# A change to a kernel

A Trainium2 kernel in raw Bass. Each change is traced through the code before it is run; then its result is given, and at the end why.

## The inputs

From the reference program:

~~~python
kernel_name = 'mk_gnn_ffn_d1_gnn_r32_88c1e4'
~~~

The reference program's inputs, by name, type and shape:

~~~text
x: float32 [3125, 256]
src: int32 [53125]
dst: int32 [53125]
L0_gnn_weight: float32 [256, 256]
L0_gnn_bias: float32 [256]
L0_ffn_U_i: float32 [256, 256]
L0_ffn_V_i: float32 [256, 256]
L0_ffn_b_i: float32 [256]
L0_ffn_U_f: float32 [256, 256]
L0_ffn_V_f: float32 [256, 256]
L0_ffn_b_f: float32 [256]
L0_ffn_U_c: float32 [256, 256]
L0_ffn_V_c: float32 [256, 256]
L0_ffn_b_c: float32 [256]
L0_ffn_U_o: float32 [256, 256]
L0_ffn_V_o: float32 [256, 256]
L0_ffn_b_o: float32 [256]
~~~

## The kernel

This version passes the check below. Parts that the changes do not touch are left out, as marked.

~~~python
from contextlib import ExitStack
import concourse.bass as bass
from concourse import mybir
F32 = mybir.dt.float32
I32 = mybir.dt.int32
U32 = mybir.dt.uint32
F16 = mybir.dt.float16
ALU = mybir.AluOpType
ACT = mybir.ActivationFunctionType
AX_X = mybir.AxisListType.X
P = 128
EPS = 1e-5
NODE_BLOCK = 125
RUN = 5
WINDOWS = 25
# ... lines 16 to 22 stand in the diff
def kernel_body(nc, x, src, dst, dst_src, w_gnn, b_gnn, U_i, V_i, b_i, U_c, V_c, b_c, U_o, V_o, b_o, out):
    N, D = x.shape
    E = src.shape[0]
    H = U_i.shape[1]
    DH = D // P
    HH = H // P
    CHUNKS = N // STEPS
    NB = NODE_BLOCK
    BLOCKS = N // NB
    GROUPS_S = STEPS // RUN
    ROWS = NB // RUN
    EDGE_ROWS = 125
    EDGE_COLS = E // EDGE_ROWS
# ... lines 36 to 38 left out
    WIN_ROWS = CHUNKS
# ... lines 40 to 43 left out
    MT = 3 * HH
    G_RUN = 8
    X_CHUNK = 5
    COLS = [(0, (CHUNKS + 1) // 2), ((CHUNKS + 1) // 2, CHUNKS)]
# ... lines 48 to 53 left out
    ORDER_S = [(FIRST_GROUP + g) % GROUPS_S for g in range(GROUPS_S)]
    ORDER = [RUN * k + s for s in ORDER_S for k in range(RUN)]
    with ExitStack() as ctx:
# ... lines 57 to 75 left out
        before = early(EDGE_ROWS, NW)
# ... lines 77 to 108 left out
        c_st = sb("c_st", [P, RUN + 1, HH, CHUNKS])
# ... lines 110 to 134 left out
        open_f = sb("open_f", [1, 1])
        open_i = sb("open_i", [1, 1], I32)
# ... lines 137 to 145 left out
        V16 = sb("V16", [P, 2, HH, 3 * H], F16)
# ... lines 147 to 152 left out
        h16 = sb("h16", [P, 2, HH, CHUNKS], F16)
# ... lines 154 to 163 left out
        TB = 2
# ... lines 165 to 170 left out
        def whole(t, m):
            return t[:, :, :, :].rearrange("p q m k -> p (q m k)")[:, 0:m * CHUNKS].rearrange("p (m k) -> p m k", m=m)
        gate_w, ig_w, hc_w, tc_w = whole(gate, MT), whole(ig, HH), whole(hc, HH), whole(tc, HH)
        gap = sb("gap", [P, 2, HH, CHUNKS - 1])
        near = sb("near", [P, 1])
        far_f = sb("far_f", [1, 1])
        far_i = sb("far_i", [1, 1], I32)
        bank = [ps(f"bank{i}", [P, 512]) for i in range(8)]
# ... lines 179 to 185 stand in the diff
        ps_out = bank[2:5]
        ps_one = bank[5]
        EDGES_FIRST = 4
        def edges_at(a, b):
            to, at_col = (bank[2 + a], b) if b < EDGES_FIRST else (bank[7], a)
            return to[:, at_col * WIN_ROWS:(at_col + 1) * WIN_ROWS]
        x_in = [sem(f"x_in{c}") for c in range(BLOCKS // X_CHUNK)]
# ... lines 193 to 210 left out
        covered_ps = sem("covered_ps")
# ... lines 212 to 226 left out
        root_ready = sem("root_ready")
# ... lines 228 to 240 left out
        counted = sem("counted")
        sum_ps = sem("sum_ps")
        x1_ready = sem("x1_ready")
# ... lines 244 to 249 left out
        gx_ready = sem("gx_ready")
        bits_early = sem("bits_early")
        e_start = sem("e_start")
        e_seed = sem("e_seed")
        e_ps = sem("e_ps")
        e_gate = sem("e_gate")
        e_hc = sem("e_hc")
        e_ig = sem("e_ig")
        e_c = sem("e_c")
        e_tc = sem("e_tc")
        e_hi = sem("e_hi")
# ... lines 261 to 271 left out
        bits_set = sem("bits_set")
# ... lines 273 to 298 left out
        def ends_round(t):
            return slot_of(t) == STEPS - 1 and t < DONE
        def c_before(t):
            return C_START if slot_of(t) == 0 else slot_of(t) % RUN
        def c_after(t):
            return C_START if ends_round(t) else (slot_of(t) + 1) % RUN
# ... lines 305 to 315 left out
        def out_at(t):
            g, k = divmod(t - LAST_ROUND - RUN - 1, RUN)
            blocks = [RUN * k + g] if t > LAST_ROUND + RUN and t <= DONE else []
            if t == DONE:
                blocks += [RUN * k + GROUPS_S - 1 for k in range(RUN)]
# ... lines 321 to 329 stand in the diff
        UNITS = MT // 2
        OUT_ENDS = (4, 8, 12, 16, 19, 22, 25)
        OUT_STARTS = (0,) + OUT_ENDS[:-1]
        def out_group(w):
# ... lines 334 to 347 stand in the diff
                one(i * 2 + 1, 1)
                one(i * 2 + 2, 0)
            one(EDGE_COLS - 2, 1)
            one(EDGE_COLS - 1, 0)
        uv_parts = [(n, u, w, w16) for u, (w, w16) in enumerate(((U_sb, U16), (V_sb, V16))) for n in range(3)]
# ... lines 353 to 364 left out
        def _(sp):
# ... lines 366 to 380 left out
            for g in range(GROUPS_S):
                sp.wait_ge(x1_ready, RUN * (g + 1))
# ... lines 383 to 392 left out
            def general_blocks():
# ... lines 394 to 398 left out
                sp.wait_ge(x1_ready, 2 * BLOCKS)
# ... lines 400 to 411 left out
        def _(pool):
# ... lines 413 to 452 left out
            def root(turn, j):
                y, t, v = rstd[:, j:j + 1], newton[:, j:j + 1], var_eps[:, j:j + 1]
                def link(ins):
                    roots[0] += 1
# ... lines 457 to 470 stand in the diff
                else:
# ... lines 472 to 481 stand in the diff
                pool.wait_ge(h_ready[q], seen)
                pool.wait_ge(hi_ready[q], seen)
                nc.gpsimd.tensor_tensor(h16[:, 1, :, c0:c1], h[:, :, c0:c1], h16[:, 0, :, c0:c1],
                                        ALU.subtract).then_inc(lo_ready[q], 1)
            def old_part(q, h, c):
                c0, c1 = COLS[q]
                nc.gpsimd.tensor_tensor(hc[:, q, :, 0:c1 - c0], h[:, :, c0:c1], c_st[:, c, :, c0:c1], ALU.mult
                                        ).then_inc(hc_ready[q], 1)
            pool.wait_ge(e_hi, HIDDEN)
            for t in range(HIDDEN + 1, DONE + 1):
                n = t - HIDDEN
                if t <= ROUGH:
# ... lines 494 to 497 left out
                    if t == ROUGH:
                        pool.sem_inc(lo_ready[0], n)
                        pool.sem_inc(lo_ready[1], n)
# ... lines 501 to 507 left out
            def general_block(j):
# ... lines 509 to 511 left out
                def one(e, b):
                    turn = e + j * EDGE_COLS
                    if not isinstance(e, int) or turn >= 2:
                        pool.wait_ge(g_used, turn - (0 if isinstance(e, int) and e == 0 else 1))
                        pool.sem_inc(waits_passed)
                    nc.gpsimd.tensor_copy(g_src_now[:, b:b + 1], g_src[:, bass.ds(e, 1)]).then_inc(g_src_copied, 1)
                    pool.wait_ge(g_src_copied, turn + 1)
                    pool.sem_inc(waits_passed)
# ... lines 520 to 528 left out
            def run_round(done, starts):
                pool.wait_ge(start_ready, starts)
                pool.sem_inc(waits_passed)
# ... lines 532 to 546 left out
        def _(act):
# ... lines 548 to 557 left out
            def deviation(j0, j1):
                sqrts[0] += 1
                act.wait_ge(var_ready, sqrts[0])
                nc.scalar.activation(sd[:, j0:j1], var_eps[:, j0:j1], ACT.Sqrt).then_inc(sqrt_ready, 1)
            def first_norm(j):
# ... lines 563 to 565 left out
                nc.scalar.activation(z[:, j % 4, :], x_sb[:, j, :], ACT.Identity, bias=shift[:, j:j + 1],
                                     scale=rstd[:, j:j + 1]).then_inc(z_ready, 1)
            for c in range(2):
                deviation(c * X_CHUNK, (c + 1) * X_CHUNK)
            for c in range(BLOCKS // X_CHUNK):
                if c > 0 and (c + 2) * X_CHUNK <= BLOCKS:
                    deviation((c + 1) * X_CHUNK, (c + 2) * X_CHUNK)
                for j in range(c * X_CHUNK, (c + 1) * X_CHUNK + (2 if (c + 1) * X_CHUNK == BLOCKS else 0)):
                    if j == 0:
                        act.wait_ge(scales_ready, 1)
                        nc.scalar.activation(W16[:, 0, :, :],
                                             w_sb[:, 0:DH * D].rearrange("p (d h) -> p d h", d=DH), ACT.Copy,
                                             scale=w_scale[:, 0:1]).then_inc(w_hi, 1)
# ... lines 579 to 594 left out
            def gates_out(j0, j1, s, k):
# ... lines 596 to 598 left out
                n = j1 - j0
                act.wait_ge(gx_ps, tile // 2 + 1)
                for half in range(2):
# ... lines 602 to 608 stand in the diff
            def early_seed(t, m0, m1):
                if m0 == 0:
                    if t == 1:
                        act.wait_ge(bits_early, 1)
                    else:
                        act.wait_ge(e_gate, 2 * (t - 1))
                    batches = -(-RUN // TB) * ((t - 1) // RUN + 1)
                    act.wait_ge(gx_ready, MT * batches)
                else:
                    act.wait_ge(e_gate, 2 * t - 1)
                nc.scalar.activation(ps_early[:, 0:(m1 - m0) * CHUNKS].rearrange("p (m k) -> p m k", k=CHUNKS),
                                     gx[:, slot_of(t), m0:m1, :], ACT.Copy).then_inc(e_seed, 1)
            def early_gate(t, m0, m1):
                act.wait_ge(e_ps, 2 * t - (1 if m0 == 0 else 0))
                nc.scalar.activation(gate_w[:, m0:m1, :],
# ... lines 624 to 631 stand in the diff
                    w = j * WINDOWS + i
                    if j < BLOCKS and out_group(w)[2]:
                        group, last, _ = out_group(w)
                        act.wait_ge(count_ps, w + 1)
                        if i == OUT_ENDS[0] - 1 and j >= 2:
                            act.wait_ge(sum_ps, j - 1)
                        n0, n = RUN * (i - last), RUN * (last + 1)
                        nc.scalar.activation(counts[:, j % 2, :, n0:n0 + n],
                                             ps_count[group % 3][0:NB, 0:n * BLOCKS].rearrange(
                                                 "p (n s) -> p s n", n=n),
                                             ACT.Copy).then_inc(counted, 1)
                    if j in (3, 4) and i in (6, 14, 21):
# ... lines 644 to 646 left out
                        nc.scalar.activation(w16[:, 0, :, n * H:(n + 1) * H], w_from[:, :, n, :], ACT.Copy,
                                             scale=w_scale[:, 1 + u:2 + u]).then_inc(uv_hi, 1)
# ... lines 649 to 651 left out
                    t = early_turn(j, i, E_GATE)
                    if t:
                        early_gate(t, 0, 2 * HH)
                        early_seed(t, 2 * HH, MT)
                    t = early_turn(j, i, E_OUT_GATE)
                    if t:
                        early_gate(t, 2 * HH, MT)
# ... lines 659 to 668 stand in the diff
                            act.wait_ge(gx_ps, UNITS * (batch - 1))
                        nc.scalar.activation(z2T[:, batch % 2, 0, :, at_b, :],
                                             ps_zT[:, 0:DH * NB].rearrange("p (d n) -> p d n", d=DH),
                                             ACT.Copy).then_inc(z2T_hi, 1)
            assert tile == MT * len(BATCHES)
            def seed_ig(q, s):
                c0, c1 = COLS[q]
# ... lines 676 to 678 left out
            def seed_o(q, s):
                c0, c1 = COLS[q]
                n = c1 - c0
                nc.scalar.activation(ps_x[q][:, 0:HH * n].rearrange("p (m k) -> p m k", k=n),
                                     gx[:, bass.ds(s, 1), 2 * HH:MT, c0:c1], ACT.Copy).then_inc(o_seed[q], 1)
            def gate_ig(q, turn):
# ... lines 685 to 687 left out
                nc.scalar.activation(gate[:, q, 0:2 * HH, 0:n],
                                     ps_g[q][:, 0:2 * HH * n].rearrange("p (m k) -> p m k", k=n), ACT.Tanh,
                                     scale=w_unscale[:, 2:3]).then_inc(ig_gate[q], 1)
            def gate_o(q, turn):
# ... lines 692 to 694 left out
                nc.scalar.activation(gate[:, q, 2 * HH:MT, 0:n],
                                     ps_x[q][:, 0:HH * n].rearrange("p (m k) -> p m k", k=n), ACT.Tanh,
                                     scale=w_unscale[:, 2:3]).then_inc(o_gate[q], 1)
            def cell_tanh(q, turn, c, c0, c1):
                act.wait_ge(c_ready[q], turn)
                nc.scalar.activation(tc[:, q, :, 0:c1 - c0], c_st[:, c, :, c0:c1], ACT.Tanh,
                                     scale=0.5).then_inc(tc_ready[q], 1)
            act.wait_ge(bits_set, 1)
            for q in range(2):
                seed_ig(q, slot_of(HIDDEN + 1))
            for t in range(HIDDEN + 1, DONE + 1):
                n = t - HIDDEN
                def next_ig(q):
                    if t < DONE:
                        act.wait_ge(ig_gate[q], n)
                        seed_ig(q, slot_of(t + 1))
                def tanh_c(q):
                    cell_tanh(q, n, c_after(t), *cols_after(t, q))
# ... lines 713 to 737 left out
            def general_blocks():
                for j in range(BLOCKS):
                    general_block(j)
                act.wait_ge(gx_ready, MT * (len(BATCHES) + BLOCKS))
                act.wait_ge(bits_set, 2)
            def run_round(done, starts):
                def seed(q, s, turn):
                    act.wait_ge(ig_gate[q], turn - 1)
                    act.sem_inc(waits_passed)
                    seed_ig(q, s)
                    act.wait_ge(o_gate[q], turn - 1)
                    act.sem_inc(waits_passed)
# ... lines 750 to 773 left out
        def _(pe):
            pe.wait_ge(consts, 7)
            pe.wait_ge(before_ready, 1)
            for b in range(WIN_BATCHES):
                mm = nc.tensor.matmul(bank[7][0:WIN_ROWS, b:b + 1], before[:, b * WIN_ROWS:(b + 1) * WIN_ROWS],
                                      ones[0:EDGE_ROWS, 0:1], start=True, stop=True)
            mm.then_inc(before_ps, 1)
            for j in range(BLOCKS + 2):
                if j < BLOCKS:
# ... lines 783 to 785 left out
                    for d in range(DH):
                        mm = nc.tensor.transpose(bank[5 + j % 2][:, d * NB:(d + 1) * NB],
                                                 z[:, j % 4, d * P:(d + 1) * P], ident[0:NB, 0:NB])
                    mm.then_inc(zT_ps, 1)
                if j >= 2:
# ... lines 791 to 799 left out
                    for n, (d, w_part, z_part) in enumerate(parts):
                        mm = nc.tensor.matmul(bank[t % 2][0:NB, 0:D], zT[:, t % 3, z_part, d, :],
                                              W16[:, w_part, d, :], start=False, stop=(n == len(parts) - 1))
                    mm.then_inc(line_ps, 1)
            pe.wait_ge(edges_f, 1)
            for a in range(2):
                for b in range(WIN_BATCHES):
                    mm = nc.tensor.transpose(edges_at(a, b), win_edges_f[:, a, b, :], ident[0:WIN_ROWS, 0:WIN_ROWS])
            mm.then_inc(edges_ps, 1)
# ... lines 809 to 813 left out
            def turn_z2(t):
                pe.wait_ge(z2_ready, t + 1)
                if t >= 1:
                    pe.wait_ge(z2T_ready, t)
                for d in range(DH):
                    mm = nc.tensor.transpose(ps_zT[:, d * NB:(d + 1) * NB], z2[:, t % 2, d * P:(d + 1) * P],
                                             ident[0:NB, 0:NB])
                mm.then_inc(z2T_ps, 1)
            tile = 0
            def gates_x(n_blocks, buf, turned):
                nonlocal tile
# ... lines 825 to 837 stand in the diff
                    tile += 1
                mm.then_inc(gx_ps, 1)
            def early_products(t, m0, m1):
                pe.wait_ge(e_seed, 2 * t - (1 if m0 == 0 else 0))
                if m0 == 0:
                    if t == 1:
                        pe.wait_ge(e_start, 2)
                    else:
                        pe.wait_ge(e_hi, t - 1)
                for m in range(m0, m1):
                    for d in range(HH):
                        mm = nc.tensor.matmul(ps_early[:, (m - m0) * CHUNKS:(m - m0 + 1) * CHUNKS],
                                              V16[:, 0, d, m * P:(m + 1) * P], h16[:, 0, d, :], start=False,
                                              stop=(d == HH - 1), skip_group_check=True)
                mm.then_inc(e_ps, 1)
            pe.wait_ge(keys_ready, 1)
            pe.wait_ge(line_ready, BLOCKS)
            for j in range(BLOCKS + LAG):
                for i in range(WINDOWS):
                    w = j * WINDOWS + i
                    if j < BLOCKS:
                        group, pos, _ = out_group(w)
                        if w % HOT_WINDOWS == 0:
                            pe.wait_ge(hot_ready, w // HOT_WINDOWS + 1)
                        if pos == 0 and group >= 3:
                            pe.wait_ge(counted, group - 2)
# ... lines 864 to 867 left out
                    if (j, i) == (RUN + 3, WINDOWS - 1):
                        pe.wait_ge(uv_split, 6)
                        nc.tensor.matmul(ps_early[:, 0:2 * HH * CHUNKS], V16[:, 0, 0, 0:P],
                                         V16[:, 0, 0, 0:2 * HH * CHUNKS], start=True, stop=True).then_inc(bits_early, 1)
# ... lines 872 to 877 left out
                    for b, (j0, j1), u in gates_at(j, i):
                        gates_x(j1 - j0, b % 2, j1)
                    t, s = divmod(w - SUM_AFTER, WINDOWS)
                    if 0 <= t < BLOCKS:
                        if s == 0:
                            pe.wait_ge(counted, (t + 1) * len(OUT_ENDS))
                            if t >= 2:
                                pe.wait_ge(x1_ready, t - 1)
# ... lines 886 to 893 stand in the diff
            pe.wait_ge(gx_ready, MT * len(BATCHES))
            pe.wait_ge(e_gate, 2 * HIDDEN)
            pe.wait_ge(x1_ready, BLOCKS)
            for q, (c0, c1) in enumerate(COLS):
                for to, m in ((ps_g[q], 2 * HH), (ps_x[q], HH)):
                    mm = nc.tensor.matmul(to[:, 0:m * (c1 - c0)], V16[:, 0, 0, 0:P], V16[:, 0, 0, 0:m * (c1 - c0)],
                                          start=True, stop=True)
            mm.then_inc(bits_set, 1)
            def multiply(q, m0, m1, to, part, last):
                c0, c1 = COLS[q]
                n = c1 - c0
                v_part, h_part = part
                for m in range(m0, m1):
                    for d in range(HH):
                        mm = nc.tensor.matmul(
                            to[:, (m - m0) * n:(m - m0 + 1) * n], V16[:, v_part, d, m * P:(m + 1) * P],
                            h16[:, h_part, d, c0:c1], start=False,
                            stop=(last and d == HH - 1), skip_group_check=True)
                return mm
            def rough_products(q, n):
                pe.wait_ge(ig_seed[q], n)
                if n > 1:
                    pe.wait_ge(hi_ready[q], n - 1)
                multiply(q, 0, 2 * HH, ps_g[q], PRODUCTS[0], True).then_inc(ig_ps[q], 1)
                pe.wait_ge(o_seed[q], n)
                multiply(q, 2 * HH, MT, ps_x[q], PRODUCTS[0], True).then_inc(o_ps[q], 1)
            def full_products(q, turn, hi_seen, lo_seen):
                pe.wait_ge(ig_seed[q], turn)
                pe.wait_ge(hi_ready[q], hi_seen)
                for part in PRODUCTS[:2]:
                    multiply(q, 0, 2 * HH, ps_g[q], part, False)
                pe.wait_ge(o_seed[q], turn)
                for part in PRODUCTS[:2]:
                    multiply(q, 2 * HH, MT, ps_x[q], part, False)
                pe.wait_ge(lo_ready[q], lo_seen)
                multiply(q, 0, 2 * HH, ps_g[q], PRODUCTS[2], True).then_inc(ig_ps[q], 1)
                multiply(q, 2 * HH, MT, ps_x[q], PRODUCTS[2], True).then_inc(o_ps[q], 1)
            outs = [0]
            def turn_out(j, states):
# ... lines 933 to 937 left out
                if n >= len(ps_out):
                    pe.wait_ge(out_ready, n - len(ps_out) + 1)
                for d in range(HH):
                    mm = nc.tensor.transpose(
                        ps_out[n % len(ps_out)][0:NB, d * P:(d + 1) * P],
                        h_states[:, s, d, ROWS * k:ROWS * (k + 1), :].rearrange("p i r -> p (i r)"), ident[:, :])
                mm.then_inc(hT_ready, 1)
# ... lines 945 to 954 left out
            nc.tensor.matmul(ps_one[0:1, 0:1], near[:, :], ones[:, 0:1], start=True, stop=True).then_inc(near_ps, 1)
            def general_block(j):
                turn_block = BLOCKS + j
                bank_sum = ps_sum[turn_block % 2]
                pe.wait_ge(x1_ready, turn_block - 1)
                run = j // G_RUN * G_RUN
                def one(e, b):
# ... lines 962 to 968 left out
                    first, last = (isinstance(e, int) and e == v for v in (0, EDGE_COLS - 1))
                    nc.tensor.matmul(bank_sum[:, 0:D + 1], g_hot[:, b, :], g_rows[:, b, D:2 * D + 1],
                                     start=first, stop=False, skip_group_check=True)
                    nc.tensor.matmul(bank_sum[:, 0:D], g_hot[:, b, :], g_rows[:, b, 0:D],
                                     start=False, stop=last, skip_group_check=True).then_inc(g_used, 1)
# ... lines 974 to 977 left out
                turn_z2(turn_block)
                for u in range(UNITS):
                    gates_x(1, 0, turn_block + 1)
                pe.wait_ge(gx_ready, MT * (len(BATCHES) + j + 1))
            def general_blocks():
                for j in range(BLOCKS):
                    general_block(j)
                for q, (c0, c1) in enumerate(COLS):
                    for to, m in ((ps_g[q], 2 * HH), (ps_x[q], HH)):
                        mm = nc.tensor.matmul(to[:, 0:m * (c1 - c0)], V16[:, 0, 0, 0:P],
                                              V16[:, 0, 0, 0:m * (c1 - c0)], start=True, stop=True)
                mm.then_inc(bits_set, 1)
            def run_round(done, starts):
                def step(seen, turn):
                    full_products(0, turn, seen, seen)
                    full_products(1, turn, seen, turn)
                for r in range(RUN):
                    step(done + (starts + r), done + (1 + r))
# ... lines 996 to 1003 left out
        def _(dve):
# ... lines 1005 to 1013 left out
            def link(ins):
                counted_op(ins)
                settle()
# ... lines 1017 to 1187 left out
            def finish(j, turn):
                if turn == 0:
                    dve.wait_ge(unscales_ready, 1)
                dve.wait_ge(sum_ps, turn + 1)
                number = ps_sum[turn % 2][0:NB, D:D + 1]
                link(nc.vector.tensor_scalar(inv[:, :], number, 1.0, None, ALU.max))
                link(nc.vector.reciprocal(inv[:, :], inv[:, :]))
                link(nc.vector.tensor_tensor(inv[:, :], inv[:, :], w_unscale[0:NB, 0:1], ALU.mult))
                nc.vector.scalar_tensor_tensor(out=x_sb[:, j, :], in0=ps_sum[turn % 2][0:NB, 0:D], scalar=inv[:, 0:1],
                                               in1=x_sb[:, j, :], op0=ALU.mult, op1=ALU.add).then_inc(x1_ready, 1)
                dve.wait_ge(x1_ready, turn + 1)
                link(nc.vector.bn_stats(stats[:, j, :], x_sb[:, j, :]))
                link(nc.vector.bn_aggr(mv[:, j, :], stats[:, j, :]))
                link(to_root(j, j + 1))
                nc.vector.tensor_scalar(rstd[:, j:j + 1].bitcast(I32), var_eps[:, j:j + 1].bitcast(I32), -0.5,
                                        float(RSQRT_GUESS), ALU.mult, ALU.add).then_inc(guess_ready, 1)
            def second_norm(j, turn):
                dve.wait_ge(root_ready, turn + 1)
                if turn >= 2:
                    dve.wait_ge(z2T_ps, turn - 1)
                nc.vector.tensor_scalar(z2[:, turn % 2, :], x_sb[:, j, :], mv[:, j, 0:1], rstd[:, j:j + 1],
                                        ALU.subtract, ALU.mult).then_inc(z2_ready, 1)
            def second_low(turn, buf, pos):
                dve.wait_ge(z2T_hi, turn + 1)
                nc.vector.tensor_tensor(z2T[:, buf, 1, :, pos, :],
                                        ps_zT[:, 0:DH * NB].rearrange("p (d n) -> p d n", d=DH),
                                        z2T[:, buf, 0, :, pos, :], ALU.subtract).then_inc(z2T_ready, 1)
            def count_covered():
# ... lines 1216 to 1221 left out
                nc.vector.tensor_reduce(covered[:, :], inside, AX_X, ALU.add).then_inc(covered_ready, 1)
# ... lines 1223 to 1231 left out
            def one_hots(k):
# ... lines 1233 to 1235 left out
                of = [P, HOT_WINDOWS, P, 2]
                nc.vector.tensor_tensor(hots[:, k % RING, :, :, :, :].rearrange("p a h n g -> p (a h) n g"),
                                        iota[:, :, :].unsqueeze(1).to_broadcast(of),
                                        pairs.unsqueeze(2).to_broadcast(of), ALU.is_equal).then_inc(hot_ready, 1)
            def early_cell(t):
                dve.wait_ge(e_gate, 2 * t - 1)
                nc.vector.scalar_tensor_tensor(out=ig_w, in0=gate_w[:, 0:HH, :], scalar=1.0,
                                               in1=gate_w[:, HH:2 * HH, :], op0=ALU.add, op1=ALU.mult
# ... lines 1244 to 1255 stand in the diff
                    if w < NW and w % HOT_WINDOWS == 0:
# ... lines 1257 to 1273 stand in the diff
                        dve.wait_ge(uv_hi, n + 1)
                        nc.vector.scalar_tensor_tensor(out=w16[:, 1, :, m * H:(m + 1) * H], in0=w_from[:, :, m, :],
                                                       scalar=w_scale[:, 1 + u:2 + u],
                                                       in1=w16[:, 0, :, m * H:(m + 1) * H], op0=ALU.mult,
                                                       op1=ALU.subtract).then_inc(uv_split, 1)
                    if (j, i) == (RUN + 3, 0):
# ... lines 1280 to 1289 stand in the diff
            link(nc.vector.tensor_scalar(open_f[:, :], ps_one[0:1, 0:1], float(E), None, ALU.not_equal))
            link(nc.vector.tensor_copy(open_i[:, :], open_f[:, :]))
            def new_part(q, turn):
                n = COLS[q][1] - COLS[q][0]
                dve.wait_ge(hc_ready[q], turn)
                dve.wait_ge(ig_gate[q], turn)
                nc.vector.scalar_tensor_tensor(out=ig[:, q, :, 0:n], in0=gate[:, q, 0:HH, 0:n], scalar=1.0,
                                               in1=gate[:, q, HH:2 * HH, 0:n], op0=ALU.add, op1=ALU.mult
# ... lines 1298 to 1303 left out
            def state(q, to, n):
                return nc.vector.scalar_tensor_tensor(out=to, in0=gate[:, q, 2 * HH:MT, 0:n], scalar=1.0,
                                                      in1=tc[:, q, :, 0:n], op0=ALU.add, op1=ALU.mult)
            def seed_o(q, t):
                c0, c1 = COLS[q]
                n = c1 - c0
                if t > HIDDEN + 1:
                    dve.wait_ge(o_gate[q], t - 1 - HIDDEN)
                nc.vector.tensor_copy(ps_x[q][:, 0:HH * n].rearrange("p (m k) -> p m k", k=n),
                                      gx[:, slice(slot_of(t), slot_of(t) + 1), 2 * HH:MT, c0:c1]).then_inc(o_seed[q], 1)
            def state_next(q, t):
# ... lines 1315 to 1317 left out
                dve.wait_ge(tc_ready[q], t - HIDDEN)
                full_next = t >= ROUGH
                by = ROUGH - HIDDEN if t == ROUGH else 1
                if not ends_round(t):
                    state(q, h16[:, 0, :, c0:c1], n).then_inc(hi_ready[q], 1)
                    if full_next:
                        state(q, h[:, :, c0:c1], n).then_inc(h_ready[q], by)
                    return
                dve.wait_ge(o_ps[q], t - HIDDEN)
# ... lines 1327 to 1334 left out
                nc.vector.sem_inc(hi_ready[q], 1)
                if full_next and q == 0:
                    nc.vector.sem_inc(h_ready[0], by)
                elif full_next:
                    state(1, h[:, :, c0:c1], n).then_inc(h_ready[1], by)
# ... lines 1340 to 1344 left out
            def add_out(j):
# ... lines 1346 to 1348 left out
                nc.vector.scalar_tensor_tensor(out=x_sb[:, j, :], in0=ps_out[n % len(ps_out)][0:NB, 0:H], scalar=0.5,
                                               in1=x_sb[:, j, :], op0=ALU.mult, op1=ALU.add).then_inc(out_ready, 1)
            dve.wait_ge(line_stored, 16)
            dve.wait_ge(sum_ps, BLOCKS)
            link(nc.vector.memset(h_start[:, :, 0:1], 0.0))
            dve.wait_ge(bits_set, 1)
            for q in range(2):
                seed_o(q, HIDDEN + 1)
            for t in range(HIDDEN + 1, DONE + 1):
                n = t - HIDDEN
                def cell_after(q):
                    cell(q, n, c_after(t), *cols_after(t, q))
                if t <= ROUGH:
                    for q in range(2):
# ... lines 1363 to 1391 left out
            def general_block(j):
                link(nc.vector.tensor_scalar(g_rel, g_key, -float(j * P), None, ALU.add))
                def one(e, b):
                    turn = e + j * EDGE_COLS
                    if not isinstance(e, int) or turn >= 2:
                        dve.wait_ge(g_used, turn - (0 if isinstance(e, int) and e == 0 else 1))
                        dve.sem_inc(waits_passed)
# ... lines 1399 to 1405 left out
                dve.wait_ge(gx_ready, MT * (len(BATCHES) + j + 1))
# ... lines 1407 to 1426 left out
            def run_round(done, starts):
# ... lines 1428 to 1430 left out
                last = h_states[:, GROUPS_S - 1, :, :, RUN - 1]
# ... lines 1432 to 1485 left out
~~~

## The check

Each version is built for the chip and then run in the instruction-level simulator with its race detector on. The run must end, and the outputs must be finite and agree with the reference within bounds. A version can fail by a data race, a semaphore race, a deadlock, NaN or inf, wrong values, a read of memory that it has not written, or a refusal by the build. The simulator fills memory that was never written with NaN and refuses most reads of bytes that still belong to an earlier tile.

## Change 1, to the kernel above

~~~diff
--- before.py
+++ after.py
@@ -16,7 +16,7 @@
 HOT_WINDOWS = 4
 STEPS = 25
 FIRST_GROUP = 1
-HIDDEN = 15
+HIDDEN = 20
 ROUGH = 28
 STATE_TOL = 2.0 ** -18
 RSQRT_GUESS = 0x5F3759DF
@@ -179,7 +179,6 @@
         ps_count = [bank[2], bank[3], bank[4]]
         ps_sum = [bank[0], bank[1]]
         ps_zT = bank[5]
-        ps_gates = bank[6]
         ps_early = bank[7]
         ps_g = [bank[0], bank[1]]
         ps_x = [bank[6], bank[7]]
@@ -321,9 +320,18 @@
             return blocks
         OUT_ORDER = [RUN * k + s for s in range(GROUPS_S) for k in range(RUN)]
         PRODUCTS = [(0, 0), (1, 0), (0, 1)]
-        LAG = 4
+        LAG = 2
         SUM_AFTER = WINDOWS + 3
         FINISH_AT, NORM_AT, TURN_AT, HIGH_AT, LOW_AT = (17, 2), (10, 3), (8, 3), (12, 3), (1, 4)
+        LAST_AT = {FINISH_AT: ((24, 17), (25, 5), (26, 4)), NORM_AT: ((25, 1), (25, 15), (26, 9)),
+                   TURN_AT: ((25, 3), (25, 21), (26, 14)), HIGH_AT: ((25, 3), (25, 22), (26, 16)),
+                   LOW_AT: ((25, 7), (25, 23), (26, 17))}
+        def block_at(j, i, place):
+            last = LAST_AT[place]
+            if (j, i) in last:
+                return BLOCKS - len(last) + last.index((j, i))
+            b = j - place[1]
+            return b if i == place[0] and 0 <= b < BLOCKS - len(last) else None
         ROUND = 3.0 * 2.0 ** 22
         BATCHES = [(RUN * g + b, min(RUN * g + b + TB, RUN * (g + 1))) for g in range(GROUPS_S)
                    for b in range(0, RUN, TB)]
@@ -334,14 +342,37 @@
             j, i = divmod(w, WINDOWS)
             k = next(k for k, e in enumerate(OUT_ENDS) if i < e)
             return j * len(OUT_ENDS) + k, i - OUT_STARTS[k], i == OUT_ENDS[k] - 1
-        def gates_at(j, i):
+        LAST_GATES = {12: ((24, 20), (25, 1), (25, 7)), 13: ((26, 4), (26, 6), (26, 10)),
+                      14: ((26, 16), (26, 20), (26, 23))}
+        LAST_GATES_OUT = {12: ((24, 23), (25, 4), (25, 10)), 13: ((26, 6), (26, 8), (26, 14)),
+                          14: ((26, 18), (26, 21), (26, 24))}
+        def gates_at(j, i, out=False):
+            last = LAST_GATES_OUT if out else LAST_GATES
             return [(b, (j0, j1), u) for b, (j0, j1) in enumerate(BATCHES) for u in range(UNITS)
-                    if (j, i) == divmod((j1 + 2) * WINDOWS + 20 + 6 * u, WINDOWS)]
-        def early_turn(j, i, at_i, behind=0):
-            t = j - behind - 3 - RUN
-            return t if i == at_i and 1 <= t <= HIDDEN else 0
-        E_SEED, E_PRODUCTS, E_GATE, E_OUT, E_OUT_GATE, E_TANH = 1, 4, 8, 12, 15, 19
-        E_CELL, E_STATE = (21, 0), (9, 1)
+                    if (j, i) == (last[b][u] if b in last else
+                                  divmod((j1 + 2) * WINDOWS + 20 + 6 * u + (3 if out else 0), WINDOWS))]
+        E_SEED, E_PRODUCTS, E_GATE, E_OUT, E_OUT_GATE, E_TANH, E_CELL, E_STATE = 1, 4, 8, 12, 15, 19, 21, WINDOWS + 9
+        LAST_TURNS = {(16, E_STATE): (25, 0)}
+        for at_e, windows in ((E_SEED, ((25, 1), (25, 15), (26, 5), (26, 15))),
+                              (E_PRODUCTS, ((25, 4), (25, 20), (26, 8), (26, 18))),
+                              (E_GATE, ((25, 5), (25, 21), (26, 9), (26, 19))),
+                              (E_OUT, ((25, 11), (26, 3), (26, 11), (26, 21))),
+                              (E_OUT_GATE, ((25, 12), (26, 3), (26, 12), (26, 22))),
+                              (E_TANH, ((25, 13), (26, 4), (26, 13), (26, 23))),
+                              (E_CELL, ((25, 6), (25, 22), (26, 10), (26, 20))),
+                              (E_STATE, ((25, 14), (26, 5), (26, 14), (26, 24)))):
+            for n, window in enumerate(windows):
+                LAST_TURNS[17 + n, at_e] = window
+        def early_turn(j, i, part):
+            for t in range(1, HIDDEN + 1):
+                if (j, i) == LAST_TURNS.get((t, part), divmod((t + 3 + RUN) * WINDOWS + part, WINDOWS)):
+                    return t
+            return 0
+        def early_cols(t):
+            n = CHUNKS - 1 if ends_round(t) else CHUNKS
+            return slice(0, n), slice(CHUNKS - n, CHUNKS)
+        def gates_bank(unit):
+            return bank[4] if unit >= 13 * UNITS and unit < 15 * UNITS and unit % 2 == 0 else bank[6]
         def tiles_of(eng, one):
             one(0, 0)
             with eng.Fori(0, (EDGE_COLS - 3) // 2) as i:
@@ -457,14 +488,12 @@
                     ins.then_inc(root_seq, 1)
                     pool.wait_ge(root_seq, roots[0])
                 pool.wait_ge(guess_ready, turn + 1)
-                for n in range(3):
-                    link(nc.gpsimd.tensor_tensor(t, y, y, ALU.mult))
-                    link(nc.gpsimd.tensor_tensor(t, t, v, ALU.mult))
-                    link(nc.gpsimd.tensor_scalar(t, t, -0.5, 1.5, ALU.mult, ALU.add))
-                    last = nc.gpsimd.tensor_tensor(y, y, t, ALU.mult)
-                    if n < 2:
-                        link(last)
-                last.then_inc(root_ready, 1)
+                for three in (3.0, 12.0):
+                    link(nc.gpsimd.tensor_scalar(t, y, v, y, ALU.mult, ALU.mult))
+                    link(nc.gpsimd.tensor_scalar(y, t, -three, y, ALU.add, ALU.mult))
+                link(nc.gpsimd.tensor_scalar(t, y, v, y, ALU.mult, ALU.mult))
+                link(nc.gpsimd.tensor_scalar(t, t, -0.5 / 4096.0, 1.5 / 16.0, ALU.mult, ALU.add))
+                nc.gpsimd.tensor_tensor(y, y, t, ALU.mult).then_inc(root_ready, 1)
             def early_old_part(t):
                 if t == 1:
                     pool.wait_ge(e_start, 2)
@@ -472,10 +501,10 @@
                     pool.wait_ge(e_hi, t - 1)
                 nc.gpsimd.tensor_tensor(hc_w, h16[:, 0, :, :], c_st[:, c_before(t), :, :], ALU.mult).then_inc(e_hc, 1)
             weights_top(2, 1, 3)
-            for j in range(BLOCKS + LAG):
+            for j in range(2, BLOCKS + 4):
                 if 1 <= j - 3 - RUN <= HIDDEN:
                     early_old_part(j - 3 - RUN)
-                if 0 <= j - 2 < BLOCKS:
+                if j - 2 < BLOCKS:
                     root(j - 2, ORDER[j - 2])
             def low_part(q, h, seen):
                 c0, c1 = COLS[q]
@@ -602,7 +631,8 @@
                     m = tile % MT
                     nc.scalar.activation(
                         gx[:, RUN * s:RUN * (s + 1), m, ROWS * k:ROWS * (k + n)],
-                        ps_gates[:, half * TB * NB:half * TB * NB + n * NB].rearrange("p (i r) -> p r i", r=RUN),
+                        gates_bank(tile // 2)[:, half * TB * NB:half * TB * NB + n * NB].rearrange(
+                            "p (i r) -> p r i", r=RUN),
                         ACT.Identity, bias=gb[:, m // HH, m % HH:m % HH + 1],
                         scale=gx_scale[:, 0:1]).then_inc(gx_ready, 1)
                     tile += 1
@@ -624,8 +654,9 @@
                                      ps_early[:, 0:(m1 - m0) * CHUNKS].rearrange("p (m k) -> p m k", k=CHUNKS),
                                      ACT.Tanh, scale=w_unscale[:, 2:3]).then_inc(e_gate, 1)
             def early_tanh(t):
+                of, to = early_cols(t)
                 act.wait_ge(e_c, t)
-                nc.scalar.activation(tc_w, c_st[:, c_after(t), :, :], ACT.Tanh, scale=0.5).then_inc(e_tc, 1)
+                nc.scalar.activation(tc_w[:, :, of], c_st[:, c_after(t), :, to], ACT.Tanh, scale=0.5).then_inc(e_tc, 1)
             act.wait_ge(consts, 7)
             for j in range(BLOCKS + LAG):
                 for i in range(WINDOWS):
@@ -659,10 +690,10 @@
                     t = early_turn(j, i, E_TANH)
                     if t:
                         early_tanh(t)
-                    for _, (j0, j1), u in gates_at(*divmod(w - 3, WINDOWS)):
+                    for _, (j0, j1), u in gates_at(j, i, out=True):
                         gates_out(j0, j1, ORDER[j0] % RUN, ORDER[j0] // RUN)
-                    t = j - HIGH_AT[1]
-                    if i == HIGH_AT[0] and 0 <= t < BLOCKS:
+                    t = block_at(j, i, HIGH_AT)
+                    if t is not None:
                         act.wait_ge(z2T_ps, t + 1)
                         batch, at_b = (t // RUN) * 3 + t % RUN // TB, t % RUN % TB
                         if batch >= 2 and at_b == 0:
@@ -825,13 +856,16 @@
                 pe.wait_ge(z2T_ready, turned)
                 if tile == 0:
                     pe.wait_ge(uv_split, 3)
-                if tile >= 1:
-                    pe.wait_ge(gx_ready, tile)
+                at_unit = tile // 2
+                if tile >= 2:
+                    pe.wait_ge(gx_ready, tile - (2 if gates_bank(at_unit) is not gates_bank(at_unit - 1) else 0))
+                if at_unit == 13 * UNITS + 1:
+                    pe.wait_ge(counted, BLOCKS * len(OUT_ENDS))
                 parts = [(d, w_part, z_part) for w_part, z_part in PRODUCTS for d in range(DH)]
                 for half in range(2):
                     m = tile % MT
                     for n, (d, w_part, z_part) in enumerate(parts):
-                        mm = nc.tensor.matmul(ps_gates[:, half * TB * NB:half * TB * NB + n_blocks * NB],
+                        mm = nc.tensor.matmul(gates_bank(at_unit)[:, half * TB * NB:half * TB * NB + n_blocks * NB],
                                               U16[:, w_part, d, m * P:(m + 1) * P],
                                               z2T[:, buf, z_part, d, 0:n_blocks, :].rearrange("p s k -> p (s k)"),
                                               start=(n == 0), stop=(n == len(parts) - 1))
@@ -886,8 +920,9 @@
                         mm = sums(t, s)
                         if s == BLOCKS - 1:
                             mm.then_inc(sum_ps, 1)
-                    if i == TURN_AT[0] and 0 <= j - TURN_AT[1] < BLOCKS:
-                        turn_z2(j - TURN_AT[1])
+                    t = block_at(j, i, TURN_AT)
+                    if t is not None:
+                        turn_z2(t)
             pe.wait_ge(covered_ready, 1)
             nc.tensor.matmul(ps_one[0:1, 0:1], covered[:, :], ones[:, 0:1], start=True, stop=True
                              ).then_inc(covered_ps, 1)
@@ -1244,12 +1279,21 @@
                                                ).then_inc(e_ig, 1)
                 dve.wait_ge(e_hc, t)
                 dve.wait_ge(e_ig, t)
-                nc.vector.scalar_tensor_tensor(out=c_st[:, c_after(t), :, :], in0=hc_w, scalar=0.5, in1=ig_w,
-                                               op0=ALU.mult, op1=ALU.add).then_inc(e_c, 1)
+                of, to = early_cols(t)
+                nc.vector.scalar_tensor_tensor(out=c_st[:, c_after(t), :, to], in0=hc_w[:, :, of], scalar=0.5,
+                                               in1=ig_w[:, :, of], op0=ALU.mult, op1=ALU.add).then_inc(e_c, 1)
             def early_state(t):
                 dve.wait_ge(e_tc, t)
-                nc.vector.scalar_tensor_tensor(out=h16[:, 0, :, :], in0=gate_w[:, 2 * HH:MT, :], scalar=1.0, in1=tc_w,
-                                               op0=ALU.add, op1=ALU.mult).then_inc(e_hi, 1)
+                of, to = early_cols(t)
+                state = nc.vector.scalar_tensor_tensor(out=h16[:, 0, :, to], in0=gate_w[:, 2 * HH:MT, of], scalar=1.0,
+                                                       in1=tc_w[:, :, of], op0=ALU.add, op1=ALU.mult)
+                if not ends_round(t):
+                    state.then_inc(e_hi, 1)
+                    return
+                state.then_inc(e_start, 1)
+                nc.vector.memset(h16[:, 0, :, 0:1], 0.0).then_inc(e_start, 1)
+                dve.wait_ge(e_start, 4)
+                nc.vector.sem_inc(e_hi, 1)
             for j in range(BLOCKS + LAG):
                 for i in range(WINDOWS):
                     w = j * WINDOWS + i
@@ -1257,17 +1301,15 @@
                         one_hots(w // HOT_WINDOWS)
                     if (j, i) in weights_work:
                         weights_work[j, i]()
-                    for at_i, behind in (FINISH_AT, NORM_AT, LOW_AT):
-                        b = j - behind
-                        if i != at_i or not 0 <= b < BLOCKS:
-                            continue
-                        if (at_i, behind) == FINISH_AT:
-                            finish(ORDER[b], b)
-                        elif (at_i, behind) == NORM_AT:
-                            second_norm(ORDER[b], b)
-                        else:
-                            batch = (b // RUN) * 3 + b % RUN // TB
-                            second_low(b, batch % 2, b % RUN % TB)
+                    b = block_at(j, i, FINISH_AT)
+                    if b is not None:
+                        finish(ORDER[b], b)
+                    b = block_at(j, i, NORM_AT)
+                    if b is not None:
+                        second_norm(ORDER[b], b)
+                    b = block_at(j, i, LOW_AT)
+                    if b is not None:
+                        second_low(b, ((b // RUN) * 3 + b % RUN // TB) % 2, b % RUN % TB)
                     if j in (3, 4, 5) and i in (4, 12, 20) and 0 <= (j - 4) * 3 + (4, 12, 20).index(i) + 1 < 6:
                         n = (j - 4) * 3 + (4, 12, 20).index(i) + 1
                         m, u, w_from, w16 = uv_parts[n]
@@ -1280,10 +1322,10 @@
                         nc.vector.memset(c_st[:, :, :, :], 0.0).then_inc(e_start, 1)
                         nc.vector.memset(h16[:, 0, :, :], 0.0).then_inc(e_start, 1)
                         dve.wait_ge(e_start, 2)
-                    t = early_turn(j, i, *E_CELL)
+                    t = early_turn(j, i, E_CELL)
                     if t:
                         early_cell(t)
-                    t = early_turn(j, i, *E_STATE)
+                    t = early_turn(j, i, E_STATE)
                     if t:
                         early_state(t)
             dve.wait_ge(covered_ps, 1)
~~~

### Trace

1. Hunks, in diff order.
- `HIDDEN` goes from 15 to 20; `ps_gates` is removed.
- `LAG` goes from 4 to 2. `LAST_AT` and `block_at` place finish, norm, turn, high and low for the last three blocks.
- `gates_at(..., out)` gets tables for batches 12 to 14. `early_turn` gets tables for turns 17 to 20. `early_cols` and `gates_bank` (bank 4 or 6) are new.
- Pool: `root` is rewritten with pointer scalars, and the loop becomes `range(2, BLOCKS + 4)`.
- ACT: `gates_out` reads `gates_bank`; `early_tanh` is sliced; gates and high use the new tables.
- PE: `gates_x` has new `gx_ready` and `counted` waits; `turn_z2` uses `block_at`.
- DVE: `early_cell` and `early_state` are sliced; `e_start` and `e_hi` are incremented at a round's end; the loop dispatch changes.

2. Sizes. `ORDER` has 5 × 5 entries, so BLOCKS = 25. With 125-node blocks N = 3125 and CHUNKS = 125. `2 * HH * CHUNKS` columns in one bank fit HH = 2, giving MT = 6 and UNITS = 3. BATCHES has 15 entries: batch 12 is (20,22), 13 is (22,24), 14 is (24,25). The loops now end at (26,24).

3. Does the shorter LAG drop work? Sums: `divmod(w - 28, 25)`, so block 24 runs w = 628 to 652, (25,3) to (26,2). That is inside. Blocks 0 to 21 keep the formula; 22 to 24 use tables whose latest entry is (26,17). Gates end at (26,23) on PE and (26,24) on ACT. Turns 17 to 20 have all eight parts tabled, the last at (26,24). Pool runs j to 28, and 28-8 = 20 is the last turn. Any key in `weights_work` is left out.

4. Root arithmetic. t = v·y², then (t-3)·y = -2·y1. Next t = 4v·y1², and (t-12)(-2·y1) = 16·y2. Then t = 256v·y2², scaled by -0.5/4096 plus 1.5/16, gives (1.5-0.5v·y2²)/16, and the last product is y3. Each step is linked by `pool.wait_ge(root_seq, roots[0])`. Both pointer scalars are fp32; the Trainium skill only asks that two share a dtype, and states that for the Vector engine. The arithmetic is unchanged but for exact powers of two.

5. Banks for gates. Units 39, 41, 43 use bank 6; 40, 42, 44 use bank 4. Unit 39 follows 38 in bank 6 and waits `gx_ready` 78, all of 0 to 38. Unit 40 waits 78 and `counted` 175, so every evacuation of `ps_count` bank 4 is done. Unit 41 waits 80 (unit 39 out), 42 waits 82 (unit 40 out), 43 waits 84, 44 waits 86. Each write thus follows the read of its own bank. ACT picks the bank by `tile // 2`, the same in both halves. A later general unit 45 is in bank 6 again, long after `gx_ready` 90.

6. Does the PE order in the tail close a cycle? Batch 12 unit 0 at (24,20) waits `z2T_ready` 22, made by DVE low(21) at (25,1). Before it DVE does cell(16) at (24,21), state(16) at (25,0) and norm(22) earlier in that same window. cell(16) needs ACT gate (24,8), from PE (24,4). state(16) needs tanh(16), ACT (24,19), which needs cell(16) and the out gate fed by PE (24,12). norm(22) needs root from finish(22) at (24,17), with `sum_ps` 23 from PE (24,2). None needs PE past (24,20).

7. PE afterwards. Turn 22 at (25,3) needs norm(22) and low(21). Products 17 at (25,4) need seed (25,1) and state(16) (25,0). Unit 37 at (25,1) needs out (24,23); unit 38 at (25,7) needs out (25,4). Products 18 at (25,20) need seed (25,15) and state(17) (25,14). Turn 23 at (25,21) needs norm (25,15) and low(22) (25,7). Gates 13 at (26,4) need low(23) (25,23). Products 19 at (26,8) need (26,5) on both. Turn 24 at (26,14) needs norm (26,9). Gates 14 at (26,16) wait low(24) at DVE (26,17), which needs high(24) at ACT (26,16), from PE (26,14). DVE before it needs only tanh(19), ACT (26,13). Products 20 at (26,18) need (26,15) and (26,14). All run forward.

8. ACT, DVE and Pool. Gate 17 (25,5) follows PE (25,4); out gate and tanh 17 at (25,12), (25,13) follow PE (25,11) and cell (25,6). Turn 18 out is PE (26,3), ACT (26,3), tanh (26,4), state (26,5). Turn 20 is PE (26,18), ACT (26,19), cell (26,20), PE (26,21), ACT (26,22), (26,23), state (26,24). Pool at j = 25 needs `e_hi` 16 then guess 24 from finish (25,5); at j = 26, `e_hi` 17 (25,14) then guess 25 from (26,4). norm(24) at (26,9) and cell(18) at (25,22) get them in time.

9. Buffer reuse. High(22) starts batch 13 in `z2T` buffer 1 and waits `gx_ps` 36, so batch 11 is read. High(24) waits 39, so batch 12 is read. `ps_zT` is held by `z2T_ready`. Sum 24 in bank 0 waits `x1_ready` 23, so finish(22) has read it. `turn_z2` and `second_norm` keep their waits on each other's `z2` slot.

10. Turn 16 reads gx of the fourth group: `gx_ready` 6·12 = 72, satisfied by batch 11, out at (23,10). Turns 17 to 20 use the same bound.

11. The round's end. Does turn 20 leave column 0 unwritten? Main turns start at 21, and the removed main turn 20 was the shifting one if `ends_round(20)` holds; `slot_of` is left out, but FIRST_GROUP 1 makes turn 1 slot 5, so turn 20 is slot 24. Then of = 0:124, to = 1:125. `c_st` column 0 was zeroed by `nc.vector.memset(c_st[:, :, :, :], 0.0)`. `tc_w[of]` is tanh of the shifted c, matching `gate_w[of]`. `h16` column 0 is memset, disjoint from the shifted write; `e_start` reaches 4 before `e_hi` 20. Waits for `e_start` 2 come before in turn 1, so no other increment can meet them.

12. Does the shifted `h16` write collide with readers? It waits `e_tc` 20; ACT's tanh follows the out gate's wait on `e_ps` 40, and cell(20) waited `e_hc` 20. PE and Pool have read. Pool then waits `e_hi` HIDDEN; the PE wait before the first main product is among left-out lines. The Trainium skill gives ACT as strict FIFO.

13. Weighing. No fault was found on any schedule. The riskiest new access is gates in bank 4, closed by `pe.wait_ge(counted, BLOCKS * len(OUT_ENDS))` and the `gx_ready` wait; next the round's end, closed by `dve.wait_ge(e_start, 4)`. Left-out `weights_work` keys and main-phase lines carry the remaining risk. The forecast is that it passes.

Verdict before the run: it passes the check (chance of passing: 82 in 100).

### Result

The version failed with a data race.

~~~text
RaceCondition: Single-core race (core 0)
READ(h16) without proper synchronization with prior op WRITE(h16) which is DVE instruction #681, but this READ is only synchronized with DVE instructions through #680.
Prior Instruction I-18182 : DVE TensorScalarPtr wait:S[e_tc]>=20 out=[dt.float16@h16_set+1:[[500, 128], [125, 2], [1, 124]]] in=[dt.float32@gate_set+500:[[756, 128], [125, 2], [1, 124]], 1, dt.float32@tc_set:[[252, 128], [125, 2], [1, 124]]] op0=AluOpType.add reverse0=False op1=AluOpType.mult reverse1=False apply_transpose=False is_tensor_scalar_addr=False is_scalar_tensor_tensor=True is_tensor_tensor_scan=False negate_second_output=False  update:S[e_start]++1
Current Instruction I-9697 :  PE Matmult wait:S[ig_seed0]>=1 out=[dt.float32@bank0_set:[[512, 128], [1, 63]]] in=[dt.float16@h16_set:[[500, 128], [1, 63]], dt.float16@V16_set:[[3072, 128], [1, 128]]] start_tensor_calc=False stop_tensor_calc=False tile_size=(128, 128) tile_position=(0, 0) 
~~~

## Trying a fix

PE's first main matmul (`wait:S[ig_seed0]>=1`) reads `h16`, while DVE #681 (`wait:S[e_tc]>=20`) is `early_state(20)`, writing columns 1 to 124. PE is ordered only through #680, likely `early_cell(20)`, reached through `ig_seed0`. `rough_products` skips `hi_ready` at n = 1, and the last printed `e_hi` wait counts only 19. Before, state 15 at (24,9) preceded finish 24 at (26,17), so `pe.wait_ge(x1_ready, BLOCKS)` covered it. `LAST_AT` and `LAST_TURNS` put finish 24 at (26,4) and state 20 at (26,24), after it. PE must wait for `e_hi` HIDDEN, which follows `e_start` 4 and so covers the column-0 memset too. Placed before `bits_set`, one wait serves both column halves, and through `ig_ps` it likely covers ACT's overwrite of `gate`, which state 20 reads.

~~~diff
--- before.py
+++ after.py
@@ -929,4 +929,5 @@
             pe.wait_ge(gx_ready, MT * len(BATCHES))
             pe.wait_ge(e_gate, 2 * HIDDEN)
+            pe.wait_ge(e_hi, HIDDEN)
             pe.wait_ge(x1_ready, BLOCKS)
             for q, (c0, c1) in enumerate(COLS):
~~~

`e_hi` reaches 20 only after the shifted write and the memset have completed, so every main product reads finished `h16`. No cycle arises: state 20 needs products through PE (26,21), and DVE waits for `covered_ps`, issued before this wait. No later increment of `e_hi` is printed. The remaining risk is a second fault hidden behind this race, in left-out main lines or in the rewritten root; it looks moderate. Chance of passing: 85 in 100.

The patched version passed the check.

The pass confirms that PE's wait for `e_hi` 20 closes the reported race and builds no deadlock; the patched version was not run on a chip. It cures the fault and keeps the change. Placed before the `bits_set` matmuls, it gives up their overlap, and that of ACT's first `seed_ig` calls, with `early_state(20)`. The n = 1 branch of `rough_products` is a later place. The cover claimed for `gate` was not tested alone. The count of 19 given above for the last printed `e_hi` wait is PE's, in `early_products(20)`; Pool's printed `pool.wait_ge(e_hi, HIDDEN)` counts 20, but it does not order PE.

## Why change 1 failed

The Trainium skill's architecture page gives the rule: engines run in parallel and synchronize only through semaphores. A wait covers a write only if the counted increment follows it. Before the change, the order of two DVE instructions supplied that cover for PE's first read. A chip is open to harm: PE could read old `h16`. That PE would in fact arrive early is not run.

The trace in hindsight. Step 12 went wrong. It asked whether earlier readers had finished before the shifted write and named Pool's wait after it, then set the next reader on PE aside: "the PE wait before the first main product is among left-out lines". `rough_products` is printed whole; only its call site is not. With n = 1 it waits on `ig_seed[q]`, which is not tied to the state write, and only after its first products on `o_seed[q]`, which DVE's `seed_o` raises after that write.

Step 8 had placed state 20 at (26,24) and the last finish at (26,4). Comparing these two DVE places with the old pair would have shown the lost order.

Step 13's "No fault was found on any schedule" fell with it. Its claim that the round's end is closed by `dve.wait_ge(e_start, 4)` is false too: that wait holds back only DVE, its increment of `e_hi` included, and PE did not wait for `e_hi` 20 until the patched version. Step 11's shift to `to` = 1:125 holds, and so do the places in step 8.

Step 4 erred apart from the race, in "The arithmetic is unchanged but for exact powers of two". The old code formed `y * y` and then multiplied by `v`; the new code multiplies `y` by `v` first, so fp32 rounding can differ. The patched version's values stayed within the check's bounds.

To carry over. When a change reorders work on one engine, find each later reader on another engine that was covered only by a wait on a different, later instruction of that engine, and check that this instruction still comes after the write. Look first at a first-trip branch such as `if n > 1` that skips the direct wait.
